# Expert phase: six-deep gathered-row buffer, two parity load semaphores, a credit semaphore for freed slots, and step loops unrolled by six

A Trainium2 kernel in raw Bass, reviewed for correctness before it was run.

## The reference

~~~python
import numpy as np
import jax
import jax.numpy as jnp
def _softmax(x, axis=-1):
    return jax.nn.softmax(x, axis=axis)
def _gelu(x):
    return jax.nn.gelu(x, approximate=True)
def _silu(x):
    return jax.nn.silu(x)
def _sigmoid(x):
    return jax.nn.sigmoid(x)
def _layernorm(x, axis=-1, eps=1e-05):
    m = jnp.mean(x, axis=axis, keepdims=True)
    v = jnp.var(x, axis=axis, keepdims=True)
    return (x - m) / jnp.sqrt(v + eps)
def _scatter_add(tgt, idx, src, axis=0):
    return tgt.at[idx].add(src)
def _segment_sum(src, seg, n):
    return jax.ops.segment_sum(src, seg, n)
kernel_name = 'mk_xattn_ffn_d1_seqx_r8_934b3d'
def setup_inputs(seed: int=0):
    np.random.seed(seed)
    _w = jnp.asarray
    def _rec_inputs():
        import jax
        import jax.numpy as jnp
        _rk = jax.random.key(seed)
        x = -0.0002928 + 1 * jax.random.normal(jax.random.fold_in(_rk, 1), (64, 64, 128), jnp.float32)
        _lenS = 64 - jax.random.randint(jax.random.fold_in(_rk, 7), (64,), 0, max(1, 64 // 4) + 1, jnp.int32)
        _lenS2 = 64 - jax.random.randint(jax.random.fold_in(_rk, 8), (64,), 0, max(1, 64 // 4) + 1, jnp.int32)
        _ctx_1024P = jax.random.normal(jax.random.fold_in(_rk, 11), (64, 16, 128), jnp.float32)
        _ctx_1024c = jax.random.dirichlet(jax.random.fold_in(_rk, 511), 0.3 * jnp.ones((16,), jnp.float32), (64, 64))
        _ctx_1024t = jnp.einsum('bsk,bkd->bsd', _ctx_1024c, _ctx_1024P)
        _ctx_1024t = _ctx_1024t * jax.lax.rsqrt(jnp.mean(jnp.square(_ctx_1024t)) + 1e-12) * 0.953939
        ctx_1024 = -1.39393e-06 + 0.999914 * (_ctx_1024t + 0.3 * jax.random.normal(jax.random.fold_in(_rk, 611), (64, 64, 128), jnp.float32))
        return (x, ctx_1024)
    x, ctx_1024 = _rec_inputs()
    def _L0_xattn_setup():
        import jax, jax.numpy as jnp
        import numpy as np
        import math
        D_MODEL = 128
        N_HEADS = 16
        HEAD_DIM = D_MODEL // N_HEADS
        WINDOW = 64
        B, S = (2, 256)
        def _window_mask(seq_len: int, w: int) -> jnp.ndarray:
            idx = jnp.arange(seq_len)
            return jnp.abs(idx[:, None] - idx[None, :]) <= w
        key = jax.random.key(seed)
        ks = jax.random.split(key, 11)
        s = 1.0 / math.sqrt(D_MODEL)
        return {'query': jax.random.normal(ks[0], (B, S, D_MODEL), jnp.float32), 'key': jax.random.normal(ks[1], (B, S, D_MODEL), jnp.float32), 'value': jax.random.normal(ks[2], (B, S, D_MODEL), jnp.float32), 'Wq': jax.random.normal(ks[3], (D_MODEL, D_MODEL), jnp.float32) * s, 'bq': jnp.zeros((D_MODEL,), jnp.float32), 'Wk': jax.random.normal(ks[4], (D_MODEL, D_MODEL), jnp.float32) * s, 'bk': jnp.zeros((D_MODEL,), jnp.float32), 'Wv': jax.random.normal(ks[5], (D_MODEL, D_MODEL), jnp.float32) * s, 'bv': jnp.zeros((D_MODEL,), jnp.float32), 'Wo': jax.random.normal(ks[6], (D_MODEL, D_MODEL), jnp.float32) * s, 'bo': jnp.zeros((D_MODEL,), jnp.float32)}
    _L0_xattn_all = _L0_xattn_setup()
    _L0_xattn_in = {k: v for k, v in _L0_xattn_all.items() if k in ('Wq', 'bq', 'Wk', 'bk', 'Wv', 'bv', 'Wo', 'bo')}
    del _L0_xattn_all
    def _L0_ffn_setup():
        import jax, jax.numpy as jnp
        import numpy as np
        D_MODEL = 128
        EXPERT_DIM = 256
        N_EXPERTS = 8
        LN_EPS = 1e-05
        def _bit_quant(W):
            scale = jnp.clip(jnp.mean(jnp.abs(W), axis=-1, keepdims=True), 1e-05, None)
            w_q = jnp.clip(jnp.round(W / scale), -1.0, 1.0) * scale
            return W + jax.lax.stop_gradient(w_q - W)
        key = jax.random.key(seed)
        ks = jax.random.split(key, 7)
        x = jax.random.normal(ks[0], (4, 256, D_MODEL), dtype=jnp.float32)
        shared_w1 = jax.random.normal(ks[1], (EXPERT_DIM, D_MODEL), dtype=jnp.float32) / np.sqrt(EXPERT_DIM)
        shared_w2 = jax.random.normal(ks[2], (D_MODEL, EXPERT_DIM), dtype=jnp.float32) / np.sqrt(D_MODEL)
        expert_w1 = jax.random.normal(ks[3], (N_EXPERTS, EXPERT_DIM, D_MODEL), dtype=jnp.float32) / np.sqrt(EXPERT_DIM)
        expert_w2 = jax.random.normal(ks[4], (N_EXPERTS, D_MODEL, EXPERT_DIM), dtype=jnp.float32) / np.sqrt(D_MODEL)
        router_w = 0.02 * jax.random.normal(ks[5], (N_EXPERTS, D_MODEL), dtype=jnp.float32)
        ln_gamma = jnp.ones((D_MODEL,), dtype=jnp.float32)
        ln_beta = jnp.zeros((D_MODEL,), dtype=jnp.float32)
        return {'x': x, 'shared_w1': shared_w1, 'shared_w2': shared_w2, 'expert_w1': expert_w1, 'expert_w2': expert_w2, 'router_w': router_w, 'ln_gamma': ln_gamma, 'ln_beta': ln_beta}
    _L0_ffn_all = _L0_ffn_setup()
    _L0_ffn_in = {k: v for k, v in _L0_ffn_all.items() if k in ('shared_w1', 'shared_w2', 'expert_w1', 'expert_w2', 'router_w', 'ln_gamma', 'ln_beta')}
    del _L0_ffn_all
    return {'x': x, 'ctx_1024': ctx_1024, 'L0_xattn_Wq': _L0_xattn_in['Wq'], 'L0_xattn_bq': _L0_xattn_in['bq'], 'L0_xattn_Wk': _L0_xattn_in['Wk'], 'L0_xattn_bk': _L0_xattn_in['bk'], 'L0_xattn_Wv': _L0_xattn_in['Wv'], 'L0_xattn_bv': _L0_xattn_in['bv'], 'L0_xattn_Wo': _L0_xattn_in['Wo'], 'L0_xattn_bo': _L0_xattn_in['bo'], 'L0_ffn_shared_w1': _L0_ffn_in['shared_w1'], 'L0_ffn_shared_w2': _L0_ffn_in['shared_w2'], 'L0_ffn_expert_w1': _L0_ffn_in['expert_w1'], 'L0_ffn_expert_w2': _L0_ffn_in['expert_w2'], 'L0_ffn_router_w': _L0_ffn_in['router_w'], 'L0_ffn_ln_gamma': _L0_ffn_in['ln_gamma'], 'L0_ffn_ln_beta': _L0_ffn_in['ln_beta']}
def reference(x, ctx_1024, L0_xattn_Wq, L0_xattn_bq, L0_xattn_Wk, L0_xattn_bk, L0_xattn_Wv, L0_xattn_bv, L0_xattn_Wo, L0_xattn_bo, L0_ffn_shared_w1, L0_ffn_shared_w2, L0_ffn_expert_w1, L0_ffn_expert_w2, L0_ffn_router_w, L0_ffn_ln_gamma, L0_ffn_ln_beta):
    import jax
    import jax.numpy as jnp
    def _L0_xattn_ref(query, key, value, Wq, bq, Wk, bk, Wv, bv, Wo, bo):
        import jax, jax.numpy as jnp
        import numpy as np
        import math
        D_MODEL = 128
        N_HEADS = 16
        HEAD_DIM = D_MODEL // N_HEADS
        WINDOW = 64
        B, S = (2, 256)
        def _window_mask(seq_len: int, w: int) -> jnp.ndarray:
            idx = jnp.arange(seq_len)
            return jnp.abs(idx[:, None] - idx[None, :]) <= w
        b, s, _ = query.shape
        Q = (query @ Wq.T + bq).reshape(b, s, N_HEADS, HEAD_DIM).transpose(0, 2, 1, 3)
        K = (key @ Wk.T + bk).reshape(b, s, N_HEADS, HEAD_DIM).transpose(0, 2, 1, 3)
        V = (value @ Wv.T + bv).reshape(b, s, N_HEADS, HEAD_DIM).transpose(0, 2, 1, 3)
        scale = 1.0 / math.sqrt(HEAD_DIM)
        scores = jnp.einsum('bhqd,bhkd->bhqk', Q, K) * scale
        mask = _window_mask(s, WINDOW)
        scores = jnp.where(mask[None, None], scores, jnp.float32(-jnp.inf))
        attn = jax.nn.softmax(scores, axis=-1)
        out = jnp.einsum('bhqk,bhkd->bhqd', attn, V)
        out = out.transpose(0, 2, 1, 3).reshape(b, s, D_MODEL)
        return out @ Wo.T + bo
    def _L0_ffn_ref(x, shared_w1, shared_w2, expert_w1, expert_w2, router_w, ln_gamma, ln_beta):
        import jax, jax.numpy as jnp
        import numpy as np
        D_MODEL = 128
        EXPERT_DIM = 256
        N_EXPERTS = 8
        LN_EPS = 1e-05
        def _bit_quant(W):
            scale = jnp.clip(jnp.mean(jnp.abs(W), axis=-1, keepdims=True), 1e-05, None)
            w_q = jnp.clip(jnp.round(W / scale), -1.0, 1.0) * scale
            return W + jax.lax.stop_gradient(w_q - W)
        mu = jnp.mean(x, axis=-1, keepdims=True)
        var = jnp.mean(jnp.square(x - mu), axis=-1, keepdims=True)
        h = (x - mu) / jnp.sqrt(var + LN_EPS) * ln_gamma + ln_beta
        sw1, sw2 = (_bit_quant(shared_w1), _bit_quant(shared_w2))
        shared_out = jax.nn.silu(jnp.einsum('btd,fd->btf', h, sw1)) @ sw2.T
        probs = jax.nn.softmax(h @ router_w.T, axis=-1)
        top_prob = jnp.max(probs, axis=-1)
        top_idx = jnp.argmax(probs, axis=-1)
        ew1, ew2 = (_bit_quant(expert_w1), _bit_quant(expert_w2))
        h1 = jax.nn.silu(jnp.einsum('btd,efd->ebtf', h, ew1))
        eo = jnp.einsum('ebtf,edf->ebtd', h1, ew2)
        gate = jax.nn.one_hot(top_idx, N_EXPERTS, dtype=h.dtype) * top_prob[..., None]
        routed_out = jnp.einsum('ebtd,bte->btd', eo, gate)
        return shared_out + routed_out
    x = x + _L0_xattn_ref(_layernorm(x, axis=-1), ctx_1024, ctx_1024, L0_xattn_Wq, L0_xattn_bq, L0_xattn_Wk, L0_xattn_bk, L0_xattn_Wv, L0_xattn_bv, L0_xattn_Wo, L0_xattn_bo)
    x = x + _L0_ffn_ref(_layernorm(x, axis=-1), L0_ffn_shared_w1, L0_ffn_shared_w2, L0_ffn_expert_w1, L0_ffn_expert_w2, L0_ffn_router_w, L0_ffn_ln_gamma, L0_ffn_ln_beta)
    return x
_drawn_inputs = setup_inputs
def setup_inputs(seed=0):
    import zlib
    import numpy as np
    out = dict(_drawn_inputs(seed))
    spreads = {'L0_xattn_bq': (0.0, 0.341),
     'L0_xattn_bk': (0.0, 0.8),
     'L0_xattn_bv': (0.0, 0.1),
     'L0_xattn_bo': (0.0, 0.1),
     'L0_ffn_ln_gamma': (1.0, 0.2),
     'L0_ffn_ln_beta': (0.0, 0.336)}
    factors = {}
    for name, (base, spread) in spreads.items():
        noise = np.random.default_rng([zlib.crc32(name.encode()), seed]).standard_normal(out[name].shape)
        drawn = base * np.exp(spread * noise) if base else spread * noise
        out[name] = jnp.asarray(drawn.astype(out[name].dtype))
    for name, factor in factors.items():
        out[name] = (out[name] * factor).astype(out[name].dtype)
    return out
~~~

## The kernel before

This version passed the check below.

Parts that the change does not touch are left out, as marked.

~~~python
from contextlib import ExitStack
import concourse.bass as bass
from concourse import mybir
ALU = mybir.AluOpType
ACT = mybir.ActivationFunctionType
X = mybir.AxisListType.X
F32 = mybir.dt.float32
F16 = mybir.dt.float16
BF16 = mybir.dt.bfloat16
I32 = mybir.dt.int32
P = 128
D = 128
S = 64
HEADS, HD = 16, 8
QUADS = HEADS // 4
TILE = 128
CH = 256
NB = CH // S
EXPERTS = 8
FE = 256
BLOCKS = EXPERTS + 1
LN_EPS = 1e-5
VW = HD + 1
LNE = 4.1588830833596715
ROW = 2 * D + 4
GATE, TOKEN = 2 * D, 2 * D + 1
def block_program(nc, x, ctx_in, Wq, bq, Wk, bk, Wv, bv, Wo, bo, sw1, sw2, ew1, ew2, rw, gamma, beta, out):
    TOKENS = x.shape[0]
    NCH = TOKENS // CH
    NT = TOKENS // TILE
    SLOTS = -(-((TOKENS + EXPERTS * (TILE - 1)) // TILE) // 8) * 8
    STEPS = SLOTS // 2
    NOWHERE = float(2 * TOKENS)
    SCALE = float(HD) ** -0.5
    W_LOADS = 21
    qk_dram = nc.dram_tensor("qk_terms", (NCH, 2, 4, 4, 32, CH), F16).ap()
    by_expert = nc.dram_tensor("rows_by_expert", (EXPERTS * TOKENS, ROW), F32).ap()
    with ExitStack() as stack:
        def sb(name, shape, dt=F32):
            return stack.enter_context(nc.sbuf_tensor(name, shape, dt))
        def sem(name):
            return stack.enter_context(nc.semaphore(name))
        ident = sb("ident", [P, P])
        identb = sb("identb", [P, P], BF16)
        identh = sb("identh", [P, P], F16)
        w_in = sb("w_in", [P, 4, P])
        wT = sb("wT", [P, 3, P])
        woT = sb("woT", [64, 2, P])
        b_col = sb("b_col", [P, 2])
        bv_col = sb("bv_col", [64, 2])
        bo_row = sb("bo_row", [P, D])
        b_row = sb("b_row", [P, D])
        ln_col = sb("ln_col", [P, 2])
# ... lines 54 to 69 left out
        t2 = sb("t2", [P, BLOCKS, 2, D], F16)
        zeros = sb("zeros", [P, ROW])
        lne = sb("lne", [P, 1])
        x_in = sb("x_in", [P, 2, 2, D])
# ... lines 74 to 80 left out
        xn = sb("xn", [P, 2, 2, D])
        xcT = sb("xcT", [P, 2, 4, TILE])
        qk_hl = sb("qk_hl", [P, 2, 2, CH], F16)
        q_t = sb("q_t", [P, 2, QUADS, CH], F16)
# ... lines 85 to 101 left out
        nmr2 = sb("nmr2", [P, 2])
        rows = sb("rows", [P, 2, 2, ROW])
        hT32 = sb("hT32", [P, CH])
        top = sb("top", [P, 2])
# ... lines 106 to 130 left out
        prod8 = sb("prod8", [P, EXPERTS, EXPERTS])
        upto8 = sb("upto8", [P, EXPERTS])
        start8 = sb("start8", [P, EXPERTS])
        sl_ge = sb("sl_ge", [P, SLOTS, EXPERTS])
        sl_e = sb("sl_e", [P, SLOTS])
        sl_oh = sb("sl_oh", [P, SLOTS, EXPERTS])
        sl_m = sb("sl_m", [P, SLOTS, EXPERTS])
        sl_m2 = sb("sl_m2", [P, SLOTS, EXPERTS])
        sl_start = sb("sl_start", [P, SLOTS])
        sl_n = sb("sl_n", [P, SLOTS])
        sl_j = sb("sl_j", [P, SLOTS])
        sl_last = sb("sl_last", [P, SLOTS])
        sl_off = sb("sl_off", [P, SLOTS])
        sl_row = sb("sl_row", [P, SLOTS])
        sl_v1 = sb("sl_v1", [P, SLOTS])
        sl_v2 = sb("sl_v2", [P, SLOTS])
        valid = sb("valid", [P, SLOTS])
        sl_ec = sb("sl_ec", [P, SLOTS])
        sl_base = sb("sl_base", [P, SLOTS])
        tab = sb("tab", [1, 2, SLOTS], I32)
        in_rows = sb("in_rows", [P, 4, 2, ROW])
        h32 = sb("h32", [P, 2, CH])
        h_hi = sb("h_hi", [P, 2, CH], F16)
        h_lo = sb("h_lo", [P, 2, CH], F16)
        g32 = sb("g32", [P, 2, 2, 2, CH])
        g_hi = sb("g_hi", [P, 2, 2, 2, CH], F16)
        g_lo = sb("g_lo", [P, 2, 2, 2, CH], F16)
        sh_out = sb("sh_out", [P, 2, 2, D])
        ex_out = sb("ex_out", [P, 2, 2, D])
        o_sum = sb("o_sum", [P, 2, D])
        o_rows = sb("o_rows", [P, 2, 2, D])
        o_idx_f = sb("o_idx_f", [P, 2])
        o_idx = sb("o_idx", [P, 2, 2], I32)
        banks = [stack.enter_context(nc.psum_tensor(f"bank{i}", [P, 512], F32)) for i in range(8)]
        A = banks[0:2]
        ST = banks[2:4]
        AV = banks[4]
        M0, M1, M2 = banks[5:8]
        XT = (banks[0], banks[7])
        F1 = ((banks[1], banks[2]), (banks[3], banks[4]))
        YY = (banks[5], banks[6])
        w_loaded = sem("w_loaded")
        ffn_w_loaded = sem("ffn_w_loaded")
        xc_loaded = [sem("xc_loaded0"), sem("xc_loaded1")]
        res_loaded = [sem("res_loaded0"), sem("res_loaded1")]
        terms_stored = sem("terms_stored")
        terms_loaded = [sem("terms_loaded0"), sem("terms_loaded1")]
        region_cleared = sem("region_cleared")
        scattered = [sem("scattered0"), sem("scattered1")]
        rows_loaded = [sem(f"rows_loaded{m}") for m in range(4)]
        out_stored = [sem("out_stored0"), sem("out_stored1")]
        consts = sem("consts")
        vconsts = sem("vconsts")
        w_turned = sem("w_turned")
        w_kept = sem("w_kept")
        bv_proj = sem("bv_proj")
        bo_ready = sem("bo_ready")
        signs = sem("signs")
        t_turned = sem("t_turned")
        t_kept = sem("t_kept")
        stats_done = sem("stats_done")
        xn_ready = sem("xn_ready")
        xc_turned = sem("xc_turned")
        xcT_ready = sem("xcT_ready")
        q_proj, k_proj, v_proj = sem("q_proj"), sem("k_proj"), sem("v_proj")
        qk_hi_done = sem("qk_hi_done")
        qk_lo_done = sem("qk_lo_done")
        v_hi_done = sem("v_hi_done")
        v_lo_done = sem("v_lo_done")
        a_done = sem("a_done")
# ... lines 201 to 239 left out
        tab_done = sem("tab_done")
        h_turned = sem("h_turned")
        h32_done = sem("h32_done")
        h_done = sem("h_done")
# ... lines 244 to 248 left out
        sum_done = sem("sum_done")
        o_done = sem("o_done")
        EARLY, LATE = (3, NCH - 5), NCH + 2
        def chunks(eng, body):
            for c in range(EARLY[0]):
                body(c, c % 2, c)
            with eng.Fori(EARLY[0], EARLY[1] - 1, 2) as c:
                body(c, 1, EARLY[0])
                body(c + 1, 0, EARLY[0] + 1)
            for c in range(EARLY[1], LATE):
                body(c, c % 2, c)
        def twos(c, r, shift):
            return (c + (shift + 2 - (r + shift) % 2)) * 8
        def carry_waits(eng):
            eng.sem_inc(carried, 1)
        def v_sums(hp):
            return M1[64 * hp:64 * hp + 64, 0:CH].rearrange("p (bq pp d) -> p bq pp d", pp=2, d=HD)
        def v_part(t, r, hp, lo=0, hi=HD):
            return t[64 * hp:64 * hp + 64, r].rearrange("p b (q hp) pp d -> p hp (b q) pp d", hp=2)[:, hp, :, :, lo:hi]
        def has(j):
            return 0 <= j < NCH
        def steps(eng, body):
            for u in range(4):
                body(u, u % 4, u)
            with eng.Fori(4, STEPS - 7, 4) as u:
                for m in range(4):
                    body(u + m, m, 4 + m)
            for u in range(STEPS - 4, STEPS):
                body(u, u % 4, u)
        def fours(u, m):
            return (u + (4 - m)) * 8
        block = stack.enter_context(nc.Block())
        x_v = x.rearrange("(c t p) d -> c p t d", p=P, t=2)
        c_v = ctx_in.rearrange("(c t p) d -> c p t d", p=P, t=2)
        @block.sync
        def _(sp):
            def load_xc(c, r):
                sp.dma_start(x_in[:, r], x_v[c]).then_inc(xc_loaded[r], 16)
                sp.dma_start(c_in[:, r], c_v[c]).then_inc(xc_loaded[r], 16)
            load_xc(0, 0)
            for i, w in enumerate((Wq, Wk, Wv)):
                sp.dma_start(w_in[:, i, :], w).then_inc(w_loaded, 16)
            for p in range(2):
                sp.dma_start(w_in[:, 3, 64 * p:64 * p + 64].rearrange("o (q r) -> o q r", q=QUADS),
                             Wo.rearrange("o (q p r) -> o p q r", q=QUADS, p=2)[:, p]).then_inc(w_loaded, 16)
            sp.dma_start(rw_in[:, :], rw).then_inc(w_loaded, 16)
            with nc.allow_non_contiguous_dma(reason="512 bytes of biases"):
                for i, b in enumerate((bq, bk)):
                    for m in range(4):
                        sp.dma_start(b_col[32 * m:32 * m + 32, i:i + 1],
                                     b.rearrange("(q m d) -> m d q", m=4, d=HD)[m].unsqueeze(2)).then_inc(w_loaded, 16)
# ... lines 300 to 312 left out
            for e in range(EXPERTS):
                sp.dma_start(by_expert[e * TOKENS:e * TOKENS + TILE], zeros[:, :]).then_inc(region_cleared, 16)
            def store_terms(c):
                sp.wait_ge(qk_lo_done, (c + 1) * 2)
# ... lines 317 to 320 left out
            def load_terms(c, r, used):
                sp.wait_ge(terms_stored, (c + 1) * 128)
                carry_waits(sp)
                if used:
                    sp.wait_ge(st_done, (c - 1) * 4)
# ... lines 326 to 336 left out
            store_terms(0)
            load_terms(0, 0, False)
            sp.wait_ge(xc_turned, 2)
            load_xc(3, 1)
            store_terms(1)
            def body(c, r, k):
                if has(k + 1):
                    load_terms(c + 1, 1 - r, k + 1 >= 2)
                if has(k):
                    load_res(c, r, k >= 2)
                if has(k + 2):
                    if has(k + 4):
                        sp.wait_ge(xc_turned, c + 3)
                        load_xc(c + 4, r)
                    store_terms(c + 2)
            chunks(sp, body)
            sp.wait_ge(tab_done, 1)
            sp.wait_ge(scattered[0], NCH * 16)
            sp.wait_ge(scattered[1], NCH * 16)
            def body(u, m, k):
                if k >= 4:
                    sp.wait_ge(o_done, u - 3)
                    carry_waits(sp)
                for i in range(2):
                    row = sp.value_load(tab[0:1, 0, bass.ds(u * 2 + i, 1)], min_val=0, max_val=EXPERTS * TOKENS - TILE)
                    sp.dma_start(in_rows[:, m, i, :], by_expert[bass.ds(row, TILE), :]).then_inc(rows_loaded[m], 16)
            steps(sp, body)
            for r in range(2):
                sp.wait_ge(out_stored[r], STEPS * 16)
        @block.gpsimd
        def _(pool):
            n = [0]
            def then(ins):
                n[0] += 1
                ins.then_inc(pchain, 1)
                pool.wait_ge(pchain, n[0])
            nc.gpsimd.memset(minus_half[:, :], -0.5)
            nc.gpsimd.memset(ones_b[:, :], 1.0)
            nc.gpsimd.memset(before[:, :], 1.0)
            then(nc.gpsimd.memset(ident[:, :], 0.0))
            then(nc.gpsimd.affine_select(out=ident[:, :], in_=ident[:, :], compare_op=ALU.not_equal, fill=1.0,
                                         base=0, pattern=[[-1, P]], channel_multiplier=1))
            nc.gpsimd.tensor_copy(identb[:, :], ident[:, :])
            nc.gpsimd.tensor_copy(identh[:, :], ident[:, :])
            nc.gpsimd.affine_select(out=before[:, :], in_=before[:, :], compare_op=ALU.is_gt, fill=0.0,
                                    base=0, pattern=[[1, P]], channel_multiplier=-1)
# ... lines 383 to 385 left out
            iotas = ((rank8[:, :], [[-1, EXPERTS]], EXPERTS, 0), (region8[:, :], [[TOKENS, EXPERTS]], 0, 0),
                     (iota8[:, :], [[1, EXPERTS]], 0, 0), (token_no[:, :], [[TILE, 2]], 0, 1),
                     (thr[:], [[0, EXPERTS], [TILE, NT]], 0, 0), (slot_no[:, :], [[1, SLOTS]], 0, 0),
                     (part_no[:, :], [[0, 1]], 0, 1))
            for o, pat, base, cm in iotas:
# ... lines 391 to 396 left out
            def normalise(c, r, k):
                pool.wait_ge(stats_done, c + 1)
                if k >= 2:
                    pool.wait_ge(xc_turned, c - 1)
                ins = nc.gpsimd.tensor_tensor(rstd[:, r], veps[:, r], minus_half[:, :], ALU.pow)
                ins.then_inc(xn_ready, 1)
                pool.wait_ge(xn_ready, c * 3 + 1)
                carry_waits(pool)
                for i in range(2):
                    nc.gpsimd.tensor_scalar(xn[:, r, i, :], x_in[:, r, i, :], mv[:, r, i, 0:1], rstd[:, r, i:i + 1],
                                            ALU.subtract, ALU.mult).then_inc(xn_ready, 1)
            for c in range(3):
                normalise(c, c % 2, c)
            pool.wait_ge(bo_ready, 1)
            pool.wait_ge(region_cleared, EXPERTS * 16)
            def e_low(T, i, k):
                pool.wait_ge(e32_done, T * 2 + 2)
                if k >= 2:
                    pool.wait_ge(av_done, T - 1)
                hi, lo = (t[:, i, 1].rearrange("p a b c -> p (a b c)") for t in (e_hi, e_lo))
                nc.gpsimd.tensor_tensor(lo, e32[:, 1].rearrange("p a b c -> p (a b c)"), hi,
                                        ALU.subtract).then_inc(e_lo_done[1], 1)
            def body(c, r, k):
                if has(k):
                    e_low(c * 2, 0, 2 * k)
                if has(k + 3):
                    normalise(c + 3, 1 - r, k + 3)
                if has(k - 1):
                    pool.wait_ge(res_loaded[1 - r], twos(c, r, -1))
                    nc.gpsimd.tensor_tensor(x_res[:, 1 - r], x_res[:, 1 - r], b_row[:, :].unsqueeze(1).to_broadcast([P, 2, D]),
                                            ALU.add).then_inc(res_ready, 1)
                if has(k):
                    e_low(c * 2 + 1, 1, 2 * k + 1)
                if has(k - 1):
                    pool.wait_ge(stats2_done, c)
                    if k >= 2:
                        pool.wait_ge(n2_done, (c - 1) * 2)
                    nc.gpsimd.tensor_tensor(rstd2[:, :], w2var[:, :], minus_half[:, :], ALU.pow).then_inc(rstd2_done, 1)
                    pool.wait_ge(rstd2_done, c * 2 - 1)
                    nc.gpsimd.tensor_tensor(nmr2[:, :], negmean2[:, :], rstd2[:, :], ALU.mult).then_inc(rstd2_done, 1)
                if has(k - 2):
                    pool.wait_ge(dest_done, c - 1)
                    pool.wait_ge(row_done, c - 1)
                    carry_waits(pool)
                    for i in range(2):
                        nc.gpsimd.indirect_dma_start(by_expert, bass.IndirectOffsetOnAxis(ap=dest[:, r, i:i + 1], axis=0),
                                                     rows[:, r, i, :], None).then_inc(scattered[r], 16)
            chunks(pool, body)
            def add_and_store(u, m, k):
                r = m % 2
                pool.wait_ge(parts_done, u + 1)
                if k >= 1:
                    pool.wait_ge(o_done, u)
                nc.gpsimd.tensor_tensor(o_sum[:], sh_out[:, r], ex_out[:, r], ALU.add).then_inc(sum_done, 1)
                pool.wait_ge(sum_done, u + 1)
                if k >= 2:
                    pool.wait_ge(out_stored[r], twos(u, r, -2) * 2)
                nc.gpsimd.tensor_tensor(o_rows[:, r], o_sum[:], in_rows[:, m, :, D:2 * D], ALU.add).then_inc(o_done, 1)
                pool.wait_ge(o_done, u + 1)
                carry_waits(pool)
                for i in range(2):
                    nc.gpsimd.indirect_dma_start(out, bass.IndirectOffsetOnAxis(ap=o_idx[:, r, i:i + 1], axis=0),
                                                 o_rows[:, r, i, :], None, bounds_check=TOKENS - 1,
                                                 oob_is_err=False).then_inc(out_stored[r], 16)
            steps(pool, add_and_store)
        @block.tensor
        def _(pe):
            mm, tr = nc.tensor.matmul, nc.tensor.transpose
            pe.wait_ge(w_loaded, W_LOADS * 16)
            pe.wait_ge(consts, 1)
            for i in range(3):
                tr(A[0][:, i * P:(i + 1) * P], w_in[:, i, :], ident[:, :])
            tr(A[0][:, 3 * P:3 * P + EXPERTS], rw_in[:, :], ident[0:EXPERTS, 0:EXPERTS])
            for p in range(2):
                last = tr(A[1][0:64, p * P:(p + 1) * P], w_in[:, 3, 64 * p:64 * p + 64], ident[:, :])
            last.then_inc(w_turned, 1)
            def turn_xc(c, r, k):
                pe.wait_ge(xn_ready, (c + 1) * 3)
                pe.wait_ge(xc_loaded[r], twos(c, r, 0) * 2)
                if k >= 4:
                    pe.wait_ge(x2_done, c - 3)
                for i in range(2):
                    tr(M0[:, i * P:(i + 1) * P], xn[:, r, i, :], ident[:, :])
                for i in range(2):
                    last = tr(M0[:, (2 + i) * P:(3 + i) * P], c_in[:, r, i, :], ident[:, :])
# ... lines 482 to 496 left out
            def scores_a(T, r, i, k):
                if i == 0:
                    pe.wait_ge(terms_loaded[r], k)
                for hh in range(2):
                    if T is not None:
                        pe.wait_ge(max_done, T * 2 - 1 + hh)
                    for b in range(2):
                        for q in (2 * hh, 2 * hh + 1):
                            t0 = i * TILE + b * S
                            last = mm(A[hh][b * S:(b + 1) * S, (q % 2) * 256:(q % 2 + 1) * 256],
                                      q_t[:, r, q, t0:t0 + S], k_t[:, r, q, 2 * i + b].rearrange("p m s -> p (m s)"), start=True, stop=True,
# ... lines 508 to 513 left out
            def scores_st(T, r, i, k):
                pe.wait_ge(negmaxT_ready, T + 1)
                for hh in range(2):
                    if k >= 1:
                        pe.wait_ge(e32_done, T * 2 - 1 + hh)
                    for pr in range(4):
# ... lines 520 to 523 left out
                        for b in range(2):
                            t0 = i * TILE + b * S
                            last = mm(ST[hh][:, pr * 128 + b * S:pr * 128 + (b + 1) * S],
                                      k_t[:, r, q, 2 * i + b, m:m + 2, :].rearrange("p m s -> p (m s)"), q_t[:, r, q, t0:t0 + S],
# ... lines 528 to 543 left out
            def turn_attn(c, r, before_it):
                pe.wait_ge(attn_done, (c + 1) * 4)
                before_it()
                carry_waits(pe)
                for b in range(NB):
                    last = tr(M1[0:64, b * P:(b + 1) * P], attn[:, r, b].rearrange("p a b -> p (a b)"), ident[:, :])
# ... lines 550 to 564 left out
            def route(c, before_it):
                pe.wait_ge(hT_ready, c + 1)
                before_it()
                for i in range(2):
                    last = mm(M2[:, i * EXPERTS:(i + 1) * EXPERTS], hT32[:, i * TILE:(i + 1) * TILE], rwT[:, :],
                              start=True, stop=True)
                last.then_inc(logits_done, 1)
# ... lines 572 to 595 left out
            turn_negmax(0, 0, nothing)
            def body(c, r, k):
                if has(k):
                    scores_st(c * 2, r, 0, k)
# ... lines 600 to 625 left out
                if has(k + 1):
                    scores_a(c * 2 + 2, 1 - r, 0, twos(c, r, 1) * 5)
                if has(k):
                    attend(c * 2, r, 0, k)
# ... lines 630 to 638 left out
                if has(k - 2):
                    count(c - 2, k, lambda: pe.wait_ge(negmaxT_ready, c * 2 + 3) if has(k + 1)
                          else pe.wait_ge(shifted_done, c - 1))
            chunks(pe, body)
            pe.wait_ge(seen_done, NCH)
            pe.wait_ge(dest_done, NCH)
            mm(M2[:, 0:EXPERTS], ones_b[:, :], seen[:, :], start=True, stop=True).then_inc(counts_done, 1)
            pe.wait_ge(signs, 1)
            pe.wait_ge(max_done, NT * 2)
            pe.wait_ge(e32_done, NT * 2)
            pe.wait_ge(attn_done, NT * 2)
            places = [A[0], A[1], ST[0], ST[1], AV]
            for n in range(4 * BLOCKS):
                e, c = (n % (2 * BLOCKS)) // 2, n % 2
                src = sign1[:, e, c, :] if n < 2 * BLOCKS else sign2[:, e, c * P:(c + 1) * P]
                last = tr(places[n // 8][:, :].bitcast(F16)[:, (n % 8) * P:(n % 8 + 1) * P], src, identh[:, :])
                if n % 8 == 7 or n == 4 * BLOCKS - 1:
                    last.then_inc(t_turned, 1)
            pe.wait_ge(t_kept, 3)
            for e in range(BLOCKS):
                last = mm(places[e // 4][:, (e % 4) * D:(e % 4 + 1) * D], s2[:, e:e + 1].to_broadcast([P, P]), ident[:, :],
                          start=True, stop=True, skip_group_check=True)
            last.then_inc(t_turned, 1)
            pe.wait_ge(t_kept, 6)
            def experts_of(u):
                return [pe.value_load(tab[0:1, 1, bass.ds(u * 2 + i, 1)], min_val=0, max_val=EXPERTS - 1) for i in range(2)]
            def turn_h(u, m, k):
                r = m % 2
                pe.wait_ge(rows_loaded[m], fours(u, m))
                if k >= 2:
                    pe.wait_ge(h32_done, u - 1)
                for i in range(2):
                    last = tr(XT[r][:, i * TILE:(i + 1) * TILE], in_rows[:, m, i, 0:D], ident[:, :])
                last.then_inc(h_turned, 1)
            def layer1(u, r, k, experts):
                pe.wait_ge(h_done, u + 1)
                if k >= 2:
                    pe.wait_ge(g32_done, u - 1)
                for c in range(2):
                    for n, h in enumerate((h_hi, h_lo)):
                        mm(F1[r][0][:, c * CH:(c + 1) * CH], t1[:, 0, c, :], h[:, r, :], start=(n == 0), stop=(n == 1))
                for i, e in enumerate(experts):
                    for c in range(2):
                        for n, h in enumerate((h_hi, h_lo)):
                            last = mm(F1[r][1][:, c * CH + i * TILE:c * CH + (i + 1) * TILE],
                                      t1[:, bass.ds(e + 1, 1), c, :].rearrange("p a b -> p (a b)"),
                                      h[:, r, i * TILE:(i + 1) * TILE], start=(n == 0), stop=(n == 1))
                last.then_inc(f1_done, 1)
            def layer2(u, r, k, experts):
                pe.wait_ge(g_done, u + 1)
                if k >= 2:
                    pe.wait_ge(parts_done, u - 1)
                for i, e in enumerate(experts):
                    for w in range(2):
                        o = YY[r][:, (2 * w + i) * D:(2 * w + i + 1) * D]
                        for n in range(4):
                            c, g = n // 2, (g_hi, g_lo)[n % 2]
                            wt = t2[:, 0, c, :] if w == 0 else t2[:, bass.ds(e + 1, 1), c, :].rearrange("p a b -> p (a b)")
                            last = mm(o, g[:, r, w, c, i * TILE:(i + 1) * TILE], wt, start=(n == 0), stop=(n == 3))
                last.then_inc(f2_done, 1)
            def body(u, m, k):
                r = m % 2
                now = experts_of(u)
                last = experts_of(u - 1) if k >= 1 else None
                if k + 1 < STEPS:
                    turn_h(u + 1, (m + 1) % 4, k + 1)
                layer1(u, r, k, now)
                if k >= 1:
                    layer2(u - 1, 1 - r, k - 1, last)
            pe.wait_ge(tab_done, 1)
            turn_h(0, 0, 0)
            steps(pe, body)
            layer2(STEPS - 1, 1, STEPS - 1, experts_of(STEPS - 1))
        @block.scalar
        def _(act):
            fn = nc.scalar.activation
            act.wait_ge(w_turned, 1)
            for i in range(2):
                fn(wT[:, i, :].rearrange("p (m d q) -> p m d q", m=4, d=HD),
                   A[0][:, i * P:(i + 1) * P].rearrange("p (q m d) -> p m d q", q=QUADS, m=4), ACT.Copy)
            fn(wT[:, 2, :].rearrange("p (hp q pp d) -> p hp q pp d", hp=2, q=QUADS, pp=2)[:, 0],
               A[0][:, 2 * P:3 * P].rearrange("p (q pp hp d) -> p hp q pp d", q=QUADS, pp=2, hp=2)[:, 0], ACT.Copy)
            fn(wT[:, 2, :].rearrange("p (hp q pp d) -> p hp q pp d", hp=2, q=QUADS, pp=2)[:, 1],
               A[0][:, 2 * P:3 * P].rearrange("p (q pp hp d) -> p hp q pp d", q=QUADS, pp=2, hp=2)[:, 1], ACT.Copy)
            fn(rwT[:, :], A[0][:, 3 * P:3 * P + EXPERTS], ACT.Copy)
            fn(woT[:, :, :], A[1][0:64, 0:2 * P].rearrange("p (a b) -> p a b", a=2), ACT.Copy).then_inc(w_kept, 1)
# ... lines 725 to 775 left out
            keep_negmaxT(0, 0, 0)
            def body(c, r, k):
                if has(k):
                    exponentials(c * 2, 0, 2 * k, 0)
# ... lines 780 to 803 left out
                if has(k + 1):
                    keep_negmaxT(c * 2 + 2, 0, k + 1)
            chunks(act, body)
            flat = [t1[:].rearrange("p e c f -> p (e c) f"), t2[:].rearrange("p e c f -> p (e c) f")]
            places = [A[0], A[1], ST[0], ST[1], AV]
# ... lines 809 to 823 left out
            def keep_h(u, r, k):
                act.wait_ge(h_turned, u + 1)
                if k >= 2:
                    act.wait_ge(h_done, u - 1)
                fn(h32[:, r, :], XT[r][:, 0:CH], ACT.Identity, bias=ln_col[:, 1:2], scale=ln_col[:, 0:1]).then_inc(h32_done, 1)
            def silus(u, r, k, experts):
                act.wait_ge(f1_done, u + 1)
                if k >= 2:
                    act.wait_ge(g_done, u - 1)
                    act.wait_ge(f2_done, u - 1)
                for to in (g_hi, g32):
                    for c in range(2):
                        fn(to[:, r, 0, c, :], F1[r][0][:, c * CH:(c + 1) * CH], ACT.Silu, scale=s1[:, c:c + 1])
                    for i, e in enumerate(experts):
                        for c in range(2):
                            last = fn(to[:, r, 1, c, i * TILE:(i + 1) * TILE], F1[r][1][:, c * CH + i * TILE:c * CH + (i + 1) * TILE],
                                      ACT.Silu, scale=s1[:, bass.ds(e * 2 + (2 + c), 1)])
                last.then_inc(g32_done, 1)
            def body(u, m, k):
                r = m % 2
                experts = [act.value_load(tab[0:1, 1, bass.ds(u * 2 + i, 1)], min_val=0, max_val=EXPERTS - 1) for i in range(2)]
                if k + 1 < STEPS:
                    keep_h(u + 1, 1 - r, k + 1)
                silus(u, r, k, experts)
            act.wait_ge(tab_done, 1)
            keep_h(0, 0, 0)
            steps(act, body)
        @block.vector
        def _(dve):
# ... lines 853 to 859 left out
            v.memset(lne[:, :], LNE)
            v.memset(rows[:, :, :, 2 * D:ROW], 0.0)
            v.memset(seen[:, :], 0.0)
            v.memset(negmax[:], 0.0)
# ... lines 864 to 870 left out
            def x_moments(c, r, k):
                dve.wait_ge(xc_loaded[r], twos(c, r, 0) * 2)
                for i in range(2):
                    v.bn_stats(stats[:, i, :], x_in[:, r, i, :]).then_inc(st_chain, 1)
            def x_aggregate(c, r, k):
                if k >= 2:
                    dve.wait_ge(xn_ready, (c - 1) * 3)
                for i in range(2):
                    dve.wait_ge(st_chain, c * 4 + 1 + i)
                    carry_waits(dve)
                    v.bn_aggr(mv[:, r, i, :], stats[:, i, :]).then_inc(st_chain, 1)
            def x_eps(c, r):
# ... lines 883 to 920 left out
            def residual(c, r, k):
                dve.wait_ge(y_done, c + 1)
                dve.wait_ge(res_ready, c + 1)
                if k >= 2:
                    dve.wait_ge(scattered[r], twos(c, r, -2) * 2)
                v.tensor_tensor(rows[:, r, :, D:2 * D], M0[:, 0:CH].rearrange("p (a b) -> p a b", a=2), x_res[:, r],
                                ALU.add).then_inc(x2_done, 1)
# ... lines 928 to 931 left out
            def aggregate2(c, k):
                if k >= 1:
                    dve.wait_ge(rstd2_done, c * 2)
                for i in range(2):
                    dve.wait_ge(st2_chain, c * 4 + 1 + i)
                    carry_waits(dve)
                    v.bn_aggr(mv2[:, i, :], stats2[:, i, :]).then_inc(st2_chain, 1)
            def variance2(c):
# ... lines 940 to 985 left out
            def place_rows(c, r):
                dve.wait_ge(place_chain, c * 3 + 2)
                with nc.allow_low_precision(reason="whole numbers below 2 ** 24"):
                    v.tensor_reduce(dest[:, r, :], pos8m[:], X, ALU.add).then_inc(dest_done, 1)
                dve.wait_ge(place_chain, c * 3 + 3)
# ... lines 991 to 1021 left out
            v.engine_nop().then_inc(signs, 1)
            def body(c, r, k):
                now, last, routed, ahead, ahead3 = has(k), has(k - 1), has(k - 2), has(k + 1), has(k + 3)
                if ahead3:
# ... lines 1026 to 1083 left out
                if routed:
                    gate_and_token(c - 2, r)
                    place_rows(c - 2, r)
                    next_tokens(c - 2)
            chunks(dve, body)
            row8 = lambda a: a.unsqueeze(1).to_broadcast([P, SLOTS, EXPERTS])
            col8 = lambda a: a.unsqueeze(2).to_broadcast([P, SLOTS, EXPERTS])
# ... lines 1091 to 1103 left out
            then(v.tensor_reduce(sl_n[:, :], sl_m2[:], X, ALU.add))
            v.tensor_scalar(sl_last[:, :], sl_n[:, :], -float(TILE), 0.0, ALU.add, ALU.max)
            then(v.tensor_tensor(sl_j[:, :], slot_no[:, :], sl_start[:, :], ALU.subtract))
            then(v.tensor_scalar(sl_j[:, :], sl_j[:, :], float(TILE), None, ALU.mult))
            then(v.tensor_tensor(sl_off[:, :], sl_j[:, :], sl_last[:, :], ALU.min))
            v.tensor_scalar(sl_ec[:, :], sl_e[:, :], float(EXPERTS - 1), None, ALU.min)
# ... lines 1110 to 1112 left out
            then(v.tensor_tensor(valid[:, :], sl_v1[:, :], sl_v2[:, :], ALU.mult))
            then(v.scalar_tensor_tensor(sl_base[:, :], sl_ec[:, :], float(TOKENS), sl_off[:, :], ALU.mult, ALU.add))
            then(v.tensor_copy(tab[0:1, 0, :], sl_base[0:1, :]))
            v.tensor_copy(tab[0:1, 1, :], sl_ec[0:1, :]).then_inc(tab_done, 1)
            def split_h(u, r, k):
                dve.wait_ge(h32_done, u + 1)
                if k >= 2:
                    dve.wait_ge(f1_done, u - 1)
                v.tensor_copy(h_hi[:, r, :], h32[:, r, :]).then_inc(h_chain, 1)
                dve.wait_ge(h_chain, u + 1)
                v.tensor_tensor(h_lo[:, r, :], h32[:, r, :], h_hi[:, r, :], ALU.subtract).then_inc(h_done, 1)
            def low_g(u, r, k):
                dve.wait_ge(g32_done, u + 1)
                if k >= 2:
                    dve.wait_ge(f2_done, u - 1)
                src, hi, lo = (t[:, r].rearrange("p a b c -> p (a b c)") for t in (g32, g_hi, g_lo))
                v.tensor_tensor(lo, src, hi, ALU.subtract).then_inc(g_done, 1)
            def scale_sums(u, m, k, experts):
                r = m % 2
                dve.wait_ge(f2_done, u + 1)
                dve.wait_ge(rows_loaded[m], fours(u, m))
                if k >= 1:
                    dve.wait_ge(parts_done, u)
                if k >= 2:
                    dve.wait_ge(sum_done, u - 1)
                    dve.wait_ge(out_stored[r], twos(u, r, -2) * 2)
                v.scalar_tensor_tensor(o_idx_f[:, :], in_rows[:, m, :, TOKEN], -NOWHERE, valid[:, bass.ds(u * 2, 2)],
                                       ALU.add, ALU.mult).then_inc(o_chain, 1)
                v.tensor_tensor(sh_out[:, r], YY[r][:, 0:2 * D].rearrange("p (a b) -> p a b", a=2),
                                s2_row[:, 0, :].unsqueeze(1).to_broadcast([P, 2, D]), ALU.mult)
                for i, e in enumerate(experts):
                    v.scalar_tensor_tensor(ex_out[:, r, i, :], YY[r][:, (2 + i) * D:(3 + i) * D], in_rows[:, m, i, GATE:GATE + 1],
                                           s2_row[:, bass.ds(e + 1, 1), :].rearrange("p a b -> p (a b)"), ALU.mult, ALU.mult)
                dve.wait_ge(o_chain, u + 1)
                v.tensor_scalar(o_idx[:, r, :], o_idx_f[:, :], NOWHERE, None, ALU.add).then_inc(parts_done, 1)
            def experts_of(u):
                return [dve.value_load(tab[0:1, 1, bass.ds(u * 2 + i, 1)], min_val=0, max_val=EXPERTS - 1) for i in range(2)]
            def body(u, m, k):
                r = m % 2
                experts = experts_of(u - 1) if k >= 1 else None
                if k + 1 < STEPS:
                    split_h(u + 1, 1 - r, k + 1)
                low_g(u, r, k)
                if k >= 1:
                    scale_sums(u - 1, (m + 3) % 4, k - 1, experts)
            dve.wait_ge(t_kept, 6)
            dve.wait_ge(tab_done, 1)
            split_h(0, 0, 0)
            steps(dve, body)
            scale_sums(STEPS - 1, 3, STEPS - 1, experts_of(STEPS - 1))
_INS = ["x", "ctx_1024", "L0_xattn_Wq", "L0_xattn_bq", "L0_xattn_Wk", "L0_xattn_bk", "L0_xattn_Wv", "L0_xattn_bv",
        "L0_xattn_Wo", "L0_xattn_bo", "L0_ffn_shared_w1", "L0_ffn_shared_w2", "L0_ffn_expert_w1", "L0_ffn_expert_w2",
        "L0_ffn_router_w", "L0_ffn_ln_gamma", "L0_ffn_ln_beta"]
def kernel(**inputs):
    import numpy as np
    import concourse.bacc as bacc
    from concourse.bass_utils import run_bass_kernel_spmd
    nc = bacc.Bacc("TRN2", target_bir_lowering=False, num_devices=1)
    arrays, args = {}, []
    for name in _INS:
        a = np.ascontiguousarray(inputs[name])
        if name in ("x", "ctx_1024"):
            shape = a.shape
            a = a.reshape(-1, shape[-1])
        arrays["in_" + name] = a
        args.append(nc.dram_tensor("in_" + name, a.shape, mybir.dt.from_np(a.dtype), kind="ExternalInput").ap())
    args.append(nc.dram_tensor("out", arrays["in_x"].shape, F32, kind="ExternalOutput").ap())
    block_program(nc, *args)
    r = run_bass_kernel_spmd(nc, [arrays], core_ids=[0])
    return r.results[0]["out"].reshape(shape)
~~~

## The change

The expert phase gathers two 128-row tiles per step from `by_expert` into `in_rows`. The change deepens that ring from four slots to six, so a load need not wait until the step four back has been added. Load completion now uses two semaphores chosen by step parity, with `h_turned` keeping same-parity loads apart. GpSimd returns slots through `rows_free`, which starts with six credits, so the sync engine can use one wait formula on every step.

~~~diff
--- before.py
+++ after.py
@@ -29,8 +29,10 @@
     NCH = TOKENS // CH
     NT = TOKENS // TILE
     SLOTS = -(-((TOKENS + EXPERTS * (TILE - 1)) // TILE) // 8) * 8
     STEPS = SLOTS // 2
+    ROWBUFS = 6
+    assert (STEPS - 8) % ROWBUFS == 0
     NOWHERE = float(2 * TOKENS)
     SCALE = float(HD) ** -0.5
     W_LOADS = 21
     qk_dram = nc.dram_tensor("qk_terms", (NCH, 2, 4, 4, 32, CH), F16).ap()
@@ -147,9 +149,9 @@
         valid = sb("valid", [P, SLOTS])
         sl_ec = sb("sl_ec", [P, SLOTS])
         sl_base = sb("sl_base", [P, SLOTS])
         tab = sb("tab", [1, 2, SLOTS], I32)
-        in_rows = sb("in_rows", [P, 4, 2, ROW])
+        in_rows = sb("in_rows", [P, ROWBUFS, 2, ROW])
         h32 = sb("h32", [P, 2, CH])
         h_hi = sb("h_hi", [P, 2, CH], F16)
         h_lo = sb("h_lo", [P, 2, CH], F16)
         g32 = sb("g32", [P, 2, 2, 2, CH])
@@ -176,9 +178,10 @@
         terms_stored = sem("terms_stored")
         terms_loaded = [sem("terms_loaded0"), sem("terms_loaded1")]
         region_cleared = sem("region_cleared")
         scattered = [sem("scattered0"), sem("scattered1")]
-        rows_loaded = [sem(f"rows_loaded{m}") for m in range(4)]
+        rows_loaded = [sem("rows_loaded0"), sem("rows_loaded1")]
+        rows_free = sem("rows_free")
         out_stored = [sem("out_stored0"), sem("out_stored1")]
         consts = sem("consts")
         vconsts = sem("vconsts")
         w_turned = sem("w_turned")
@@ -268,16 +271,14 @@
         def has(j):
             return 0 <= j < NCH
         def steps(eng, body):
             for u in range(4):
-                body(u, u % 4, u)
-            with eng.Fori(4, STEPS - 7, 4) as u:
-                for m in range(4):
-                    body(u + m, m, 4 + m)
+                body(u, u % ROWBUFS, u)
+            with eng.Fori(4, STEPS - 4 - (ROWBUFS - 1), ROWBUFS) as u:
+                for j in range(ROWBUFS):
+                    body(u + j, (4 + j) % ROWBUFS, 4 + j)
             for u in range(STEPS - 4, STEPS):
-                body(u, u % 4, u)
-        def fours(u, m):
-            return (u + (4 - m)) * 8
+                body(u, u % ROWBUFS, u)
         block = stack.enter_context(nc.Block())
         x_v = x.rearrange("(c t p) d -> c p t d", p=P, t=2)
         c_v = ctx_in.rearrange("(c t p) d -> c p t d", p=P, t=2)
         @block.sync
@@ -353,14 +354,16 @@
             sp.wait_ge(tab_done, 1)
             sp.wait_ge(scattered[0], NCH * 16)
             sp.wait_ge(scattered[1], NCH * 16)
             def body(u, m, k):
-                if k >= 4:
-                    sp.wait_ge(o_done, u - 3)
+                if k >= 2:
+                    sp.wait_ge(h_turned, u - 1)
                     carry_waits(sp)
+                sp.wait_ge(rows_free, u + 1)
+                carry_waits(sp)
                 for i in range(2):
                     row = sp.value_load(tab[0:1, 0, bass.ds(u * 2 + i, 1)], min_val=0, max_val=EXPERTS * TOKENS - TILE)
-                    sp.dma_start(in_rows[:, m, i, :], by_expert[bass.ds(row, TILE), :]).then_inc(rows_loaded[m], 16)
+                    sp.dma_start(in_rows[:, m, i, :], by_expert[bass.ds(row, TILE), :]).then_inc(rows_loaded[m % 2], 16)
             steps(sp, body)
             for r in range(2):
                 sp.wait_ge(out_stored[r], STEPS * 16)
         @block.gpsimd
@@ -452,13 +455,14 @@
                 if k >= 2:
                     pool.wait_ge(out_stored[r], twos(u, r, -2) * 2)
                 nc.gpsimd.tensor_tensor(o_rows[:, r], o_sum[:], in_rows[:, m, :, D:2 * D], ALU.add).then_inc(o_done, 1)
                 pool.wait_ge(o_done, u + 1)
-                carry_waits(pool)
+                pool.sem_inc(rows_free, 1)
                 for i in range(2):
                     nc.gpsimd.indirect_dma_start(out, bass.IndirectOffsetOnAxis(ap=o_idx[:, r, i:i + 1], axis=0),
                                                  o_rows[:, r, i, :], None, bounds_check=TOKENS - 1,
                                                  oob_is_err=False).then_inc(out_stored[r], 16)
+            pool.sem_inc(rows_free, ROWBUFS)
             steps(pool, add_and_store)
         @block.tensor
         def _(pe):
             mm, tr = nc.tensor.matmul, nc.tensor.transpose
@@ -663,9 +667,9 @@
             def experts_of(u):
                 return [pe.value_load(tab[0:1, 1, bass.ds(u * 2 + i, 1)], min_val=0, max_val=EXPERTS - 1) for i in range(2)]
             def turn_h(u, m, k):
                 r = m % 2
-                pe.wait_ge(rows_loaded[m], fours(u, m))
+                pe.wait_ge(rows_loaded[m % 2], twos(u, m % 2, 0) * 2)
                 if k >= 2:
                     pe.wait_ge(h32_done, u - 1)
                 for i in range(2):
                     last = tr(XT[r][:, i * TILE:(i + 1) * TILE], in_rows[:, m, i, 0:D], ident[:, :])
@@ -700,9 +704,9 @@
                 r = m % 2
                 now = experts_of(u)
                 last = experts_of(u - 1) if k >= 1 else None
                 if k + 1 < STEPS:
-                    turn_h(u + 1, (m + 1) % 4, k + 1)
+                    turn_h(u + 1, (m + 1) % ROWBUFS, k + 1)
                 layer1(u, r, k, now)
                 if k >= 1:
                     layer2(u - 1, 1 - r, k - 1, last)
             pe.wait_ge(tab_done, 1)
@@ -1129,9 +1133,9 @@
                 v.tensor_tensor(lo, src, hi, ALU.subtract).then_inc(g_done, 1)
             def scale_sums(u, m, k, experts):
                 r = m % 2
                 dve.wait_ge(f2_done, u + 1)
-                dve.wait_ge(rows_loaded[m], fours(u, m))
+                dve.wait_ge(rows_loaded[m % 2], twos(u, m % 2, 0) * 2)
                 if k >= 1:
                     dve.wait_ge(parts_done, u)
                 if k >= 2:
                     dve.wait_ge(sum_done, u - 1)
@@ -1153,14 +1157,14 @@
                 if k + 1 < STEPS:
                     split_h(u + 1, 1 - r, k + 1)
                 low_g(u, r, k)
                 if k >= 1:
-                    scale_sums(u - 1, (m + 3) % 4, k - 1, experts)
+                    scale_sums(u - 1, (m + ROWBUFS - 1) % ROWBUFS, k - 1, experts)
             dve.wait_ge(t_kept, 6)
             dve.wait_ge(tab_done, 1)
             split_h(0, 0, 0)
             steps(dve, body)
-            scale_sums(STEPS - 1, 3, STEPS - 1, experts_of(STEPS - 1))
+            scale_sums(STEPS - 1, (STEPS - 1) % ROWBUFS, STEPS - 1, experts_of(STEPS - 1))
 _INS = ["x", "ctx_1024", "L0_xattn_Wq", "L0_xattn_bq", "L0_xattn_Wk", "L0_xattn_bk", "L0_xattn_Wv", "L0_xattn_bv",
         "L0_xattn_Wo", "L0_xattn_bo", "L0_ffn_shared_w1", "L0_ffn_shared_w2", "L0_ffn_expert_w1", "L0_ffn_expert_w2",
         "L0_ffn_router_w", "L0_ffn_ln_gamma", "L0_ffn_ln_beta"]
 def kernel(**inputs):
~~~

## The check

The check is the build for the chip, then a run in the instruction-level simulator with its race detector on. The run must end, and the outputs must be finite and agree with the reference within bounds. The ways it can end:

A. it passes
B. a data race: two accesses to the same memory (SBUF, PSUM or DRAM) that nothing orders, a PSUM bank conflict among them
C. a semaphore race: a wait that different increments can meet, or an increment or clear that is not ordered with a wait and can change what the wait sees
D. deadlock or hang: instructions wait on each other for ever, whether the build finds the cycle, the simulator stops, or the run times out
E. NaN or inf turns up in an output or on the way
F. wrong values: finite, but they differ from the reference by more than the check allows
G. a read of memory that was never written or still holds another tile's data, or an access out of bounds
H. the build refuses the kernel: no space, an operand or instruction that the hardware rules do not allow, or a check of the builder such as low-precision accumulation
I. the chip stops the program with an error

## The review, before the run

With 4096 tokens, `SLOTS` is 40 and `STEPS` is 20. The assert holds because 12 % 6 = 0.

**Loop trips and slot indices.** The prologue covers u = 0..3. `Fori(4, 11, 6)` starts at 4 and 10, covering 4..15, and the tail covers 16..19. In the loop `m` is `(4 + j) % ROWBUFS`, which equals u % 6 because 4 and 10 are both 4 mod 6. `turn_h(u + 1, (m + 1) % ROWBUFS, …)` gives slot 4 for step 10. `scale_sums(u - 1, (m + ROWBUFS - 1) % ROWBUFS, …)` gives slot 3 for steps 3 and 9. The last call uses 19 % 6 = 1. Six is even, so `r = m % 2` is still the step parity for the other double buffers.

**Slot reuse.** SP writes `in_rows[:, m]`. PE reads the first 128 columns, DVE reads the token and gate columns, and GpSimd reads the residual. GpSimd waits for `parts_done` before its sums and for `o_done` at u+1 before `pool.sem_inc(rows_free, 1)`. DVE finishes in order, and the PE read precedes DVE through `f2_done`. Load u needs step u-6 freed: 6 + (u-6+1) = u+1, exactly the value in `sp.wait_ge(rows_free, u + 1)`. The initial six cover u = 0..5. All `rows_free` increments come from GpSimd in program order. The replaced `carry_waits(pool)` was also a `sem_inc`, so the wait before the indirect store is still carried.

**Load semaphores.** Each step adds 32 to `rows_loaded[u % 2]`. The wait is `twos(u, r, 0) * 2` = (u + 2 - r) * 16: 32 for u = 0 and 1, 64 for u = 2 and 3, and 320 for u = 18 and 19. Two DMA groups in flight on one semaphore would let partial counts mix, as the Trainium skill's DMA page warns. Here load u waits `h_turned >= u - 1`, so `turn_h(u-2)` has finished. That transpose waited for both DMAs of u-2. Same-parity groups are therefore strictly ordered, in the pattern already used by `xc_loaded` and `xc_turned`.

**Place of least trust.** The DVE wait on `rows_loaded[m % 2]` in `scale_sums` is no longer ordered before the next increments of that semaphore, since loads u+2 and u+4 may already be landing. The wait is a lower bound. Every increment up to its threshold precedes every later one through PE, `h_turned` and SP. DVE already follows the load through `f2_done`. No other set of increments can meet the threshold, so a detector that follows ordering should accept it. A stricter rule could object.

**Deadlock.** `turn_h(0)` precedes the PE steps, and loads 0 and 1 need no transpose. Load u needs `turn_h(u-2)`, whose own waits are only for load u-2 and `keep_h(u-4)`. Load u also needs GpSimd step u-6, whose `layer2` runs in PE body u-5 after `turn_h(u-4)`. Every dependency points backwards. The initial credit is issued after GpSimd's chunk loop without waiting on SP's step loop.

**Other buffers when loads run earlier.** The old gate on `o_done` could have hidden an ordering, so these reuses were checked:
- `XT` is gated by `h32_done`, and `h32` by `h_done`.
- `h_hi` and `h_lo` are gated by `f1_done`, and `F1` by `g32_done`.
- `g32` and `g_hi` are gated by `g_done` and `f2_done`, and `g_lo` by `f2_done`.
- `YY` is gated by `parts_done`.
- `sh_out` and `ex_out` are gated by `sum_done`, and `o_idx` and `o_rows` by `out_stored`.

None relied on the loading gate. PSUM bank assignments are unchanged.

**Space and build.** `in_rows` grows from 8320 to 12480 bytes per partition. A rough sum of the tensors is near 160 KiB, against about 208 KiB usable in the skill's SBUF page, though some allocations are not shown. One semaphore fewer is used overall. Six-way unrolling adds short-lived `value_load` registers.

**Numerics and bounds.** The arithmetic, operands and row indices are unchanged. Table indices in the loop reach 31 of 40.

Chances: A 74%, B 4%, C 11%, D 3%, E 0.5%, F 2%, G 1%, H 4%, I 0.5%.

Forecast: A.

## The result

The version passed the check.

## An earlier try

An earlier version of this change failed with a data race:

~~~text
RaceCondition: Single-core race (core 0)
WRITE(in_rows) without proper synchronization with prior op READ(in_rows) which is DVE instruction #863, but this WRITE is only synchronized with DVE instructions through #862. The current op is SDMA packets on HWDGE queue of SP (qSPDynamicHW) engines 0,1,2,3,4,5,6,7,8,9,10,11,12,13,14,15 (#308 on engine 0).
Prior Instruction I-8849 : DVE TensorScalarPtr out=[dt.float32@o_idx_f_set:[[2, 128], [1, 2]]] in=[dt.float32@in_rows_set+2337:[[3120, 128], [260, 2]], -8192, dt.float32@valid_set:R[DVE_tmp_8852][[40, 128], [1, 2]]] op0=AluOpType.add reverse0=False op1=AluOpType.mult reverse1=False apply_transpose=False is_tensor_scalar_addr=False is_scalar_tensor_tensor=True is_tensor_tensor_scan=False negate_second_output=False  update:S[o_chain]++1
Current Instruction I-591 :  SP DMACopy out=[dt.float32@in_rows_set+2080:[[3120, 128], [1, 260]], R64[SP_bcreg0_lo:SP_bcreg0_hi]] in=[dt.float32@rows_by_expert_set:R[SP_tmp_589][[260, 128], [1, 260]], R64[SP_bcreg0_lo:SP_bcreg0_hi]] queue=qSPDynamicHW mode=Copy oob_is_err=True cce_op=AluOpType.bypass single_packet=False ant_dge_precooked=True  update:S[rows_loaded0]+=16
~~~

From that version to this one:

~~~diff
--- before.py
+++ after.py
@@ -174,18 +174,19 @@
         w_loaded = sem("w_loaded")
         ffn_w_loaded = sem("ffn_w_loaded")
         xc_loaded = [sem("xc_loaded0"), sem("xc_loaded1")]
         res_loaded = [sem("res_loaded0"), sem("res_loaded1")]
         terms_stored = sem("terms_stored")
         terms_loaded = [sem("terms_loaded0"), sem("terms_loaded1")]
         region_cleared = sem("region_cleared")
         scattered = [sem("scattered0"), sem("scattered1")]
         rows_loaded = [sem("rows_loaded0"), sem("rows_loaded1")]
+        rows_free = sem("rows_free")
         out_stored = [sem("out_stored0"), sem("out_stored1")]
         consts = sem("consts")
         vconsts = sem("vconsts")
         w_turned = sem("w_turned")
         w_kept = sem("w_kept")
         bv_proj = sem("bv_proj")
         bo_ready = sem("bo_ready")
         signs = sem("signs")
         t_turned = sem("t_turned")
@@ -351,21 +352,20 @@
                     store_terms(c + 2)
             chunks(sp, body)
             sp.wait_ge(tab_done, 1)
             sp.wait_ge(scattered[0], NCH * 16)
             sp.wait_ge(scattered[1], NCH * 16)
             def body(u, m, k):
                 if k >= 2:
                     sp.wait_ge(h_turned, u - 1)
                     carry_waits(sp)
-                if k >= ROWBUFS:
-                    sp.wait_ge(o_done, u - (ROWBUFS - 1))
-                    carry_waits(sp)
+                sp.wait_ge(rows_free, u + 1)
+                carry_waits(sp)
                 for i in range(2):
                     row = sp.value_load(tab[0:1, 0, bass.ds(u * 2 + i, 1)], min_val=0, max_val=EXPERTS * TOKENS - TILE)
                     sp.dma_start(in_rows[:, m, i, :], by_expert[bass.ds(row, TILE), :]).then_inc(rows_loaded[m % 2], 16)
             steps(sp, body)
             for r in range(2):
                 sp.wait_ge(out_stored[r], STEPS * 16)
         @block.gpsimd
         def _(pool):
             n = [0]
@@ -450,23 +450,24 @@
                 pool.wait_ge(parts_done, u + 1)
                 if k >= 1:
                     pool.wait_ge(o_done, u)
                 nc.gpsimd.tensor_tensor(o_sum[:], sh_out[:, r], ex_out[:, r], ALU.add).then_inc(sum_done, 1)
                 pool.wait_ge(sum_done, u + 1)
                 if k >= 2:
                     pool.wait_ge(out_stored[r], twos(u, r, -2) * 2)
                 nc.gpsimd.tensor_tensor(o_rows[:, r], o_sum[:], in_rows[:, m, :, D:2 * D], ALU.add).then_inc(o_done, 1)
                 pool.wait_ge(o_done, u + 1)
-                carry_waits(pool)
+                pool.sem_inc(rows_free, 1)
                 for i in range(2):
                     nc.gpsimd.indirect_dma_start(out, bass.IndirectOffsetOnAxis(ap=o_idx[:, r, i:i + 1], axis=0),
                                                  o_rows[:, r, i, :], None, bounds_check=TOKENS - 1,
                                                  oob_is_err=False).then_inc(out_stored[r], 16)
+            pool.sem_inc(rows_free, ROWBUFS)
             steps(pool, add_and_store)
         @block.tensor
         def _(pe):
             mm, tr = nc.tensor.matmul, nc.tensor.transpose
             pe.wait_ge(w_loaded, W_LOADS * 16)
             pe.wait_ge(consts, 1)
             for i in range(3):
                 tr(A[0][:, i * P:(i + 1) * P], w_in[:, i, :], ident[:, :])
             tr(A[0][:, 3 * P:3 * P + EXPERTS], rw_in[:, :], ident[0:EXPERTS, 0:EXPERTS])
~~~

## Which parts matter

Each of these was run through the same check:

- the change without its part at lines 357 to 456 (from `if k >= 4:`) of the kernel before: was refused by the build ("IndexError: list index out of range /   line 284, in block_program: @block.sync /   line 364, in _: steps(sp, body)")

## Why

**The rule that frees a slot.** SP overwrites `in_rows[:, m]` after `sp.wait_ge(rows_free, u + 1)`, which stands on every step. GpSimd puts in 6 credits before its steps and one more per step, after `pool.wait_ge(o_done, u + 1)`. From u = 6 on, the value u + 1 is therefore reached only when step u - 6 has freed its slot. For u = 10 the wait is for 11, which is 6 credits plus steps 0 to 4, and slot 4 was last used by step 4. That step's DVE reads are behind `pool.wait_ge(parts_done, u + 1)`. Its PE read is earlier still, behind `f2_done`.

**The earlier try shows what breaks.** It had the same six slots and the same `h_turned` gate, but guarded the reuse wait with `if k >= ROWBUFS:`. In the loop `k` is a build-time number, `4 + j`, and it does not grow with the trips.

`STEPS` is 20, so the loop covers u = 4..9 and 10..15. At j = 0 and j = 1, `k` is 4 and 5, the guard is false, and no wait is built for either trip. That is harmless for u = 4 and 5, which fill their slots for the first time. At u = 10 the load overwrites slot 4 with the `h_turned` gate as its one wait of its own; the `o_done` wait at u = 9 asked for 4, which covers steps 0 to 3 and not step 4.

The report agrees. The write starts at element 2080, which is 4 × 520, slot 4. The read starts at 2337, which is 257 further on: the `TOKEN` column of the same slot.

The reported gap also follows from the code. At u = 10, `sp.wait_ge(h_turned, u - 1)` asks for 9, so `turn_h(8)` is done. PE issues that at the start of body 7, after body 6 ran `layer2(5)`, which waited for `g_done` 6, that is `low_g(5)`. In DVE body 5, `scale_sums(4)` comes next after `low_g(5)`, and its first instruction is the read in the report. Ordering "only synchronized with DVE instructions through #862" stops just before that read.

The old guard `k >= 4` was sound because the prologue has four steps: every loop body has `k` of at least 4. The remaining lower-bound guards in these step bodies, `k >= 1` and `k >= 2`, hold in the loop for the same reason.

**Two load semaphores.** Each step adds 32 to `rows_loaded[m % 2]`. The wait `twos(u, m % 2, 0) * 2` gives (u + 2 - u % 2) × 16: 32 at u = 0, 320 at u = 18, the tenth even step. Load u waits for `turn_h(u-2)`, and that transpose waited for the whole of load u-2, so increments of two same-parity loads do not mix. Dropping that gate would let a later load help meet an earlier wait; not run. The late DVE wait on the same semaphore was accepted by the detector.

**The credit's place.** `pool.sem_inc(rows_free, 1)` follows the wait on `o_done`, so the add that reads the residual columns is finished. Placing it before that wait could free the slot before that add has read it; not run.

**Parts left out.** Restoring the old SP and GpSimd lines gave "IndexError: list index out of range": `rows_loaded[m]` indexes a list of two with m up to 3 in the prologue. This shows only that the lines depend on the new list.

**Not settled.** The step from the failed try replaced the guard and the semaphore together. An unguarded wait on `o_done` alone was not run. No run shows whether the deeper ring is faster.

## On a chip

No run on a chip is shown. By the code, each step's two loads share one semaphore and consumers wait for the full 32 per step; the Trainium skill's page "DMA: Bandwidth & Descriptors" says intermediate values do not tell which bytes have landed, so the `h_turned` gate between same-parity loads matters there too. Nothing shown tells the timing on hardware.

## The review in hindsight

The forecast was right. The deciding step was "6 + (u-6+1) = u+1, exactly the value in `sp.wait_ge(rows_free, u + 1)`", together with the order of same-parity loads through `h_turned`. Its doubt about the late DVE wait on `rows_loaded` was argued by ordering, and the detector agreed.

One real gap: it checked slot numbers for both loop trips but never compared the static `k` conditions with the four-step prologue. That is the very point on which the earlier try failed at u = 10. In this version the reuse wait has no condition and `k >= 2` is true throughout the loop, so the omission did no harm. The review also did not say that a guard `k >= ROWBUFS` on this wait would have dropped it at u = 10 and 11.

## What to carry to other kernels

When a ring gets deeper, compare every guard such as `if k >= DEPTH` with the number of peeled steps before the loop. If `k` is a build-time number inside the loop, a threshold above the peeled count drops the wait on every trip for some bodies, although here only the first trip could do without it. A credit semaphore filled with the depth in advance allows one unconditional wait; check it by writing credits as depth plus steps freed, and see that each credit follows waits that cover every reader of the slot.
